# A change to a kernel

A Trainium2 kernel in raw Bass. Each change is traced through the code before it is run; then its result is given, and at the end why.

## The inputs

From the reference program:

~~~python
kernel_name = 'mk_adj_preln_d4_adj_r2_6878c0'
~~~

The reference program's inputs, by name, type and shape:

~~~text
x: float32 [128, 128, 128]
adj: float32 [128, 128, 128]
nodemask: float32 [128, 128]
L0_gnn_weight: float32 [256, 128]
L0_gnn_bias: float32 [128]
L1_gnn_weight: float32 [5, 128, 128]
L1_gnn_w_ih: float32 [384, 128]
L1_gnn_w_hh: float32 [384, 128]
L1_gnn_b_ih: float32 [384]
L1_gnn_b_hh: float32 [384]
L2_gnn_gamma: float32 [128]
L2_gnn_beta: float32 [128]
L2_gnn_W_self: float32 [128, 128]
L2_gnn_W_neigh: float32 [128, 128]
L3_gnn_eps: float32 [1]
L3_gnn_W1: float32 [128, 256]
L3_gnn_b1: float32 [256]
L3_gnn_W2: float32 [256, 128]
L3_gnn_b2: float32 [128]
~~~

## The kernel

This version passes the check below. Parts that the changes do not touch are left out, as marked.

~~~python
from contextlib import ExitStack
import concourse.bass as bass
from concourse import mybir
from concourse.alu_op_type import AluOpType as ALU
F32 = mybir.dt.float32
F16 = mybir.dt.float16
I32 = mybir.dt.int32
ACT = mybir.ActivationFunctionType
AX = mybir.AxisListType.X
P = 128
GRAPHS = 128
GB = 4
RING = 4
NG = GRAPHS // GB
W = GB * P
LAYERS = 5
GATES = 3
LN_EPS = 1e-5
ROW_EPS = 1e-8
SH = 32.0
SW = 256.0
SLOTS = 4
QUAD = LAYERS * SLOTS
STAGGER = QUAD // SLOTS
EMPTY = sum(STAGGER * j // SLOTS for j in range(SLOTS))
RAW_AHEAD, MOMENTS_AHEAD, ROOT_AHEAD, CENTRE_AHEAD, ROWS_AHEAD = 9, 8, 7, 6, 5
NQ = NG // SLOTS
def after(eng, sem, value):
    if not (isinstance(value, int) and value <= 0):
        eng.wait_ge(sem, value)
def staggered(eng, stages):
    head = max(lag for lag, _ in stages) + RING
    head += -head % RING
    def plain(t):
        for lag, stage in stages:
            if 0 <= t - lag < NG:
                stage((t - lag) // RING, (t - lag) % RING)
    for t in range(head):
        plain(t)
    with eng.Fori(0, (NG - head) // RING) as i:
        for u in range(RING):
            for lag, stage in stages:
                k = head + u - lag
                stage(i + k // RING, k % RING)
    for t in range(NG, NG + head - RING):
        plain(t)
def dma_count(q, b, back):
    return (b - back) % RING, 16 * (q + (b - back) // RING + 1)
def cols(tile, g, j=None):
    return tile[:, bass.ds(g * W, W)] if j is None else tile[:, bass.ds(g * W + j * P, P)]
def graphs(ap):
    return ap.rearrange("p (b d) -> p b d", b=GB)
def prepare(nc, c):
    with ExitStack() as ctx:
        sb = lambda name, shape, dt=F32: ctx.enter_context(nc.sbuf_tensor(name, shape, dt))
        sem = lambda name: ctx.enter_context(nc.semaphore(name))
# ... lines 57 to 65 left out
        fold = [ctx.enter_context(nc.psum_tensor(f"fold{l}", [P, W], F32)) for l in range(LAYERS)]
# ... lines 67 to 70 left out
        @block.sync
        def _(sp):
            for dst, src in ((msgT[:], c["msgT_in"].rearrange("l k c -> k l c")), (ihT[:], c["ihT_in"]),
                             (wide[:, LAYERS, :], c["hhT_in"]), (bih[:], c["bih_in"]), (bhh[:], c["bhh_in"]),
                             (c["mask"][:], c["mask_in"])):
                sp.dma_start(dst, src).then_inc(loaded, 16)
        @block.gpsimd
        def _(pool):
            nc.gpsimd.memset(c["ident"][:], 0.0).then_inc(ident0, 1)
            pool.wait_ge(ident0, 1)
            nc.gpsimd.affine_select(out=c["ident"][:], in_=c["ident"][:], compare_op=ALU.not_equal, fill=1.0,
                                    base=0, pattern=[[-1, P]], channel_multiplier=1).then_inc(ident_ok, 1)
            pool.wait_ge(extremes, 2)
            nc.gpsimd.partition_all_reduce(ext_all[:], ext[:], P,
                                           bass.bass_isa.ReduceOp.absmax).then_inc(spread, 1)
        @block.tensor
        def _(pe):
            pe.wait_ge(loaded, 6 * 16)
            for l in range(LAYERS):
                nc.tensor.matmul(fold[l][:, 0:GATES * P], msgT[:, l, :], ihT[:], start=True, stop=True)\
                  .then_inc(folded, 1)
        @block.vector
        def _(dve):
            count = [0]
            def linked(ins):
                count[0] += 1
                ins.then_inc(link, 1)
                dve.wait_ge(link, count[0])
            nc.vector.memset(c["minus_half"][:], -0.5)
            nc.vector.memset(c["ones"][:], 1.0)
            dve.wait_ge(loaded, 6 * 16)
            for l in range(LAYERS):
                dve.wait_ge(folded, l + 1)
                last = nc.vector.tensor_copy(wide[:, l, :], fold[l][:, 0:GATES * P])
            linked(last)
            flat = wide[:].rearrange("p l e -> p (l e)")
            nc.vector.tensor_reduce(ext[:, 0:1], flat, AX, ALU.max).then_inc(extremes, 1)
            nc.vector.tensor_reduce(ext[:, 1:2], flat, AX, ALU.min).then_inc(extremes, 1)
            dve.wait_ge(spread, 1)
            linked(nc.vector.tensor_tensor(top[:, 1:2], ext_all[:, 0:1], ext_all[:, 1:2], ALU.max))
            linked(nc.vector.tensor_scalar(top[:, 2:3].bitcast(I32), top[:, 1:2].bitcast(I32), 0x7F800000, None,
                                           ALU.bitwise_and))
            linked(nc.vector.tensor_scalar(top[:, 0:1], top[:, 2:3], 2.0 ** -60, None, ALU.max))
            linked(nc.vector.reciprocal(top[:, 3:4], top[:, 0:1]))
            linked(nc.vector.tensor_scalar(wscale[:], top[:, 3:4], SW, None, ALU.mult))
            nc.vector.tensor_scalar(c["gscale"][:], top[:, 0:1], 1.0 / (SW * SH), None, ALU.mult)
            nc.vector.tensor_scalar(c["bhn"][:], bhh[:, 2:3], wscale[:], SH, ALU.mult, ALU.mult)
            nc.vector.tensor_tensor(c["brz"][:], bih[:, 0:2], bhh[:, 0:2], ALU.add)
            nc.vector.tensor_copy(c["bin"][:], bih[:, 2:3])
            hi, lo = (c[n][:].rearrange("p l e -> p (l e)") for n in ("w_hi", "w_lo"))
            linked(nc.vector.tensor_scalar(hi, flat, wscale[:], None, ALU.mult))
            nc.vector.scalar_tensor_tensor(lo, flat, wscale[:], hi, ALU.mult, ALU.subtract).then_inc(done, 1)
            dve.wait_ge(done, 1)
def statistics(nc, dve, x_of, stats, stats_done, mv, moments_done, var, var_ready, nth):
    def raw():
        for j in range(GB):
            last = nc.vector.bn_stats(stats[:, j, :], x_of(j))
        last.then_inc(stats_done, 1)
    def moments():
        dve.wait_ge(stats_done, nth)
        nc.vector.nop(nofuse=True)
        for j in range(GB):
            last = nc.vector.bn_aggr(mv[:, j, :], stats[:, j, :])
        last.then_inc(moments_done, 1)
    def variance():
        dve.wait_ge(moments_done, nth)
        nc.vector.tensor_scalar(var, mv[:, :, 1], LN_EPS, None, ALU.add).then_inc(var_ready, 1)
    return raw, moments, variance
def per_node(ap):
    return ap.to_broadcast([P, GB, P])
def layer0(nc, c):
    x, adjT, pattern, sums = c["x"], c["adjT"], c["pattern"], c["sums"]
    with ExitStack() as ctx:
        sb = lambda name, shape, dt=F32: ctx.enter_context(nc.sbuf_tensor(name, shape, dt))
        sem = lambda name: ctx.enter_context(nc.semaphore(name))
        ring = lambda name, n, shape, dt=F32: [sb(f"l0_{name}{b}", shape, dt) for b in range(n)]
        ps = lambda name, shape: ctx.enter_context(nc.psum_tensor(name, shape, F32))
        wcat = sb("l0_wcat", [P, 2, P])
        bias = sb("l0_bias", [P, GB, P])
        adj = ring("adj", RING, [P, GB, P])
        hn = ring("hn", RING, [P, GB, P])
        hT = ring("hT", 2, [P, GB, P])
        aT = ring("aT", 2, [P, GB, P])
        u = ring("u", 2, [P, GB, P + 1])
        pre = ring("pre", 2, [P, GB, P])
        stats = ring("stats", 2, [P, GB, 6])
        mv = ring("mv", 2, [P, GB, 2])
        var = ring("var", 2, [P, GB])
        rstd = ring("rstd", RING, [P, GB])
        rinv = ring("rinv", 2, [P, GB])
        psA, psH = ps("l0_psA", [P, GB, P]), ps("l0_psH", [P, GB, P])
        ps1 = [ps(f"l0_ps1{b}", [P, GB, 2 * P]) for b in range(2)]
        ps2 = ps("l0_ps2", [P, 2, W])
        of_graph = lambda j: ps2[:, j // 2, bass.ds(j % 2 * (P + 1), P + 1)]
        row_part = ps2[:, :, 0:2 * (P + 1)].rearrange("p t (j d) -> p t j d", j=2)[:, :, :, P]
        column_part = ps2[:, 1, W - GB:W]
        w_loaded = sem("l0_w_loaded")
        x_loaded = [sem(f"x_loaded{b}") for b in range(RING)]
        adj_loaded = [sem(f"adj_loaded{b}") for b in range(RING)]
        kept = [sem(f"kept{b}") for b in range(RING)]
        (stats_done, moments_done, var_ready, rstd_ready, centred, rows_ready, pattern_done, rows_turned,
         adj_turned, hT_done, aT_done, first_done, columns_ready, u_done, own_done, columns_done, sums_done,
         ones_set, biased, row_done, rinv_done, second_done, gathered, x_done) = (
            sem("l0_" + n) for n in (
                "stats_done moments_done var_ready rstd_ready centred rows_ready pattern_done rows_turned "
                "adj_turned hT_done aT_done first_done columns_ready u_done own_done columns_done "
                "sums_done ones_set biased row_done rinv_done second_done gathered x_done").split())
        block = ctx.enter_context(nc.Block())
        def at_most_all(count):
            return min(count, NG) if isinstance(count, int) else count
        @block.sync
        def _(sp):
            sp.dma_start(wcat[:], c["l0_w_in"].rearrange("(t k) o -> k t o", t=2)).then_inc(w_loaded, 16)
            sp.dma_start(bias[:], c["l0_b_in"].rearrange("p (b d) -> p b d", b=GB)).then_inc(w_loaded, 16)
            def load(q, b):
                g = RING * q + b
                after(sp, stats_done, g - 3)
                nc.sync.nop(nofuse=True)
                sp.dma_start(graphs(cols(x, g)), c["x_in"][bass.ts(g, GB)].rearrange("b n d -> n b d"))\
                  .then_inc(x_loaded[b], 16)
                after(sp, adj_turned, g - 3)
                after(sp, pattern_done, g - 3)
                nc.sync.nop(nofuse=True)
                sp.dma_start(adj[b][:], c["adj_in"][bass.ts(g, GB)].rearrange("b n d -> n b d"))\
                  .then_inc(adj_loaded[b], 16)
            def keep(q, b):
                g = RING * q + b
                sp.wait_ge(aT_done, g + 1)
                nc.sync.nop(nofuse=True)
                sp.dma_start(graphs(cols(adjT, g)), aT[b % 2][:]).then_inc(kept[b], 16)
            staggered(sp, [(4, keep), (0, load)])
            for b in range(RING):
                sp.wait_ge(kept[b], 16 * NG // RING)
        @block.gpsimd
        def _(pool):
            def centre(q, b):
                g = RING * q + b
                pool.wait_ge(var_ready, g + 1)
                nc.gpsimd.tensor_tensor(rstd[b][:], var[b % 2][:], c["minus_half"][:], ALU.pow)\
                  .then_inc(rstd_ready, 1)
                after(pool, rows_turned, g - 3)
                nc.gpsimd.tensor_tensor(hn[b][:], graphs(cols(x, g)), per_node(mv[b % 2][:, :, 0:1]),
                                        ALU.subtract).then_inc(centred, 1)
            def add_bias(q, b):
                g = RING * q + b
                pool.wait_ge(own_done, g + 1)
                nc.gpsimd.tensor_tensor(pre[b % 2][:], pre[b % 2][:], bias[:], ALU.add).then_inc(biased, 1)
            staggered(pool, [(5, add_bias), (1, centre)])
        @block.vector
        def _(dve):
            def of(q, b):
                g = RING * q + b
                return statistics(nc, dve, lambda j: cols(x, g, j), stats[b % 2], stats_done, mv[b % 2],
                                  moments_done, var[b % 2][:], var_ready, g + 1)
            def raw(q, b):
                g = RING * q + b
                dve.wait_ge(x_loaded[b], dma_count(q, b, 0)[1])
                after(dve, centred, g - 1)
                of(q, b)[0]()
            def binary(q, b):
                g = RING * q + b
                dve.wait_ge(adj_loaded[b], dma_count(q, b, 0)[1])
                nc.vector.tensor_scalar(graphs(cols(pattern, g)), adj[b][:], 0.0, None, ALU.not_equal)\
                  .then_inc(pattern_done, 1)
            def column_sums(q, b):
                g = RING * q + b
                dve.wait_ge(columns_ready, g + 1)
                nc.vector.tensor_copy(sums[:, bass.ds(g * 2 * GB + GB, GB)], column_part)\
                  .then_inc(columns_done, 1)
            def row_sums(q, b):
                g = RING * q + b
                dve.wait_ge(second_done, g + 1)
                dve.wait_ge(columns_ready, at_most_all(g + 3))
                nc.vector.tensor_copy(sums[:, bass.ds(g * 2 * GB, GB)].rearrange("p (t j) -> p t j", t=2),
                                      row_part).then_inc(sums_done, 1)
            def safe_sums(q, b):
                g = RING * q + b
                dve.wait_ge(sums_done, g + 1)
                nc.vector.tensor_scalar(rinv[b % 2][:], sums[:, bass.ds(g * 2 * GB, GB)], ROW_EPS, None, ALU.add)\
                  .then_inc(row_done, 1)
            def inverse(q, b):
                dve.wait_ge(row_done, RING * q + b + 1)
                nc.vector.reciprocal(rinv[b % 2][:], rinv[b % 2][:]).then_inc(rinv_done, 1)
            def gather(q, b):
                g = RING * q + b
                dve.wait_ge(biased, g + 1)
                dve.wait_ge(rinv_done, g + 1)
                for j in range(GB):
                    last = nc.vector.scalar_tensor_tensor(pre[b % 2][:, j, :], of_graph(j)[:, 0:P],
                                                          rinv[b % 2][:, j:j + 1], pre[b % 2][:, j, :],
                                                          ALU.mult, ALU.add)
                last.then_inc(gathered, 1)
            def close(q, b):
                g = RING * q + b
                dve.wait_ge(gathered, g + 1)
                nc.vector.scalar_tensor_tensor(cols(x, g), pre[b % 2][:].rearrange("p b d -> p (b d)"), 0.0,
                                               cols(x, g), ALU.max, ALU.add).then_inc(x_done, 1)
            for b in range(2):
                nc.vector.memset(u[b][:, :, P:P + 1], 1.0).then_inc(ones_set, 1)
            staggered(dve, [(5, row_sums), (1, raw), (5, safe_sums), (1, lambda q, b: of(q, b)[1]()),
                            (5, inverse), (3, column_sums), (1, lambda q, b: of(q, b)[2]()), (5, gather),
                            (1, binary), (5, close)])
            dve.wait_ge(x_done, NG)
        @block.scalar
        def _(act):
            def scale(q, b):
                g = RING * q + b
                act.wait_ge(centred, g + 1)
                act.wait_ge(rstd_ready, g + 1)
                for j in range(GB):
                    last = nc.scalar.activation(hn[b][:, j, :], hn[b][:, j, :], ACT.Copy,
                                                scale=rstd[b][:, j:j + 1])
                last.then_inc(rows_ready, 1)
            def turned(q, b):
                g = RING * q + b
                act.wait_ge(rows_turned, g + 1)
                after(act, first_done, g - 1)
                nc.scalar.activation(hT[b % 2][:], psH[:], ACT.Relu).then_inc(hT_done, 1)
                act.wait_ge(adj_turned, g + 1)
                after(act, second_done, g - 1)
                before, count = dma_count(q, b, 2)
                after(act, kept[before], count)
                nc.scalar.activation(aT[b % 2][:], psA[:], ACT.Copy).then_inc(aT_done, 1)
            def products(q, b):
                g = RING * q + b
                act.wait_ge(first_done, g + 1)
                after(act, second_done, g - 1)
                nc.scalar.activation(u[b % 2][:, :, 0:P], ps1[b % 2][:, :, P:2 * P], ACT.Copy).then_inc(u_done, 1)
                after(act, x_done, g - 1)
                nc.scalar.activation(pre[b % 2][:], ps1[b % 2][:, :, 0:P], ACT.Copy).then_inc(own_done, 1)
            staggered(act, [(2, scale), (3, turned), (4, products)])
            act.wait_ge(own_done, NG)
        @block.tensor
        def _(pe):
            def turn(q, b):
                g = RING * q + b
                pe.wait_ge(adj_loaded[b], dma_count(q, b, 0)[1])
                after(pe, aT_done, g)
                for j in range(GB):
                    last = nc.tensor.transpose(psA[:, j, :], adj[b][:, j, :], c["ident"][:])
                last.then_inc(adj_turned, 1)
                pe.wait_ge(rows_ready, g + 1)
                after(pe, hT_done, g)
                for j in range(GB):
                    last = nc.tensor.transpose(psH[:, j, :], hn[b][:, j, :], c["ident"][:])
                last.then_inc(rows_turned, 1)
            def columns(q, b):
                g = RING * q + b
                pe.wait_ge(adj_loaded[b], dma_count(q, b, 0)[1])
                after(pe, columns_done, g)
                after(pe, gathered, g - 2)
                for j in range(GB):
                    last = nc.tensor.matmul(column_part[:, j:j + 1], adj[b][:, j, :], c["ones"][:],
                                            start=True, stop=True)
                last.then_inc(columns_ready, 1)
            def first(q, b):
                g = RING * q + b
                pe.wait_ge(hT_done, g + 1)
                after(pe, own_done, g - 1)
                for j in range(GB):
                    last = nc.tensor.matmul(ps1[b % 2][:, j, :], hT[b % 2][:, j, :],
                                            wcat[:].rearrange("k t o -> k (t o)"), start=True, stop=True)
                last.then_inc(first_done, 1)
            def second(q, b):
                g = RING * q + b
                pe.wait_ge(u_done, g + 1)
                pe.wait_ge(aT_done, g + 1)
                after(pe, gathered, g)
                pe.wait_ge(columns_done, at_most_all(g + 2))
                for j in range(GB):
                    last = nc.tensor.matmul(of_graph(j), aT[b % 2][:, j, :], u[b % 2][:, j, :],
                                            start=True, stop=True)
                last.then_inc(second_done, 1)
            pe.wait_ge(w_loaded, 32)
            pe.wait_ge(ones_set, 2)
            staggered(pe, [(5, second), (3, columns), (3, turn), (4, first)])
def layer1(nc, c):
    x, pattern, w_hi, w_lo, sums, no_sum = (c[n] for n in "x pattern w_hi w_lo sums no_sum".split())
    R_, Z_, N_ = range(GATES)
    with ExitStack() as ctx:
        sb = lambda name, shape, dt=F32: ctx.enter_context(nc.sbuf_tensor(name, shape, dt))
        sem = lambda name: ctx.enter_context(nc.semaphore(name))
        ps = lambda name: ctx.enter_context(nc.psum_tensor(name, [P, W], F32))
        state = [sb(f"state{j}", [P, W]) for j in range(SLOTS)]
        state_hi = [sb(f"state_hi{j}", [P, W], F16) for j in range(SLOTS)]
        state_lo = [sb(f"state_lo{j}", [P, W], F16) for j in range(SLOTS)]
        node_hi = [sb(f"node_hi{b}", [P, W], F16) for b in range(2)]
        node_lo = [sb(f"node_lo{b}", [P, W], F16) for b in range(2)]
        agg_hi = [sb(f"agg_hi{b}", [P, W], F16) for b in range(2)]
        agg_lo = [sb(f"agg_lo{b}", [P, W], F16) for b in range(2)]
        cand = [sb(f"cand{b}", [P, W]) for b in range(2)]
        zgate = [sb(f"zgate{b}", [P, W]) for b in range(2)]
        diff = sb("diff", [P, W])
        rows = sb("rows", [P, W])
# ... lines 365 to 367 left out
        rstd = sb("l1_rstd", [P, GB])
        psT = [ps(f"psT{b}") for b in range(2)]
        psQ = [ps(f"psQ{b}") for b in range(2)]
        psR, psZ, psI, psH = ps("psR"), ps("psZ"), ps("psI"), ps("psHn")
        (r_ready, z_ready, i_ready, h_ready, r_done, z_done, reset_done, pre_done, n_done, diff_done,
         gated, state_new) = (sem(n) for n in (
# ... lines 374 to 389 left out
        def steps_before(q, k):
            if isinstance(q, int):
                return sum(place(0, p)[0] for p in range(QUAD * q + k))
            return q * QUAD + (k - EMPTY)
# ... lines 394 to 401 left out
        def enters(q, k, by):
            busy, new, group, _ = place(q, k + by)
            return busy and new, group
        @block.tensor
        def _(pe):
            def gate(bank, gate_at, layer, hi, lo, start, stop):
                w_at = bass.ts(gate_at, P)
                nc.tensor.matmul(bank[:], w_hi[:, layer, w_at], hi, start=start, stop=False)
                nc.tensor.matmul(bank[:], w_hi[:, layer, w_at], lo, start=False, stop=False)
                return nc.tensor.matmul(bank[:], w_lo[:, layer, w_at], hi, start=False, stop=stop)
            def turn(bank, src):
                for j in range(GB):
                    last = nc.tensor.transpose(bank[:, bass.ts(j, P)], src[:, bass.ts(j, P)], c["ident"][:])
                return last
            def transposes(q, k):
                busy, new, group, _ = place(q, k)
                b = k % 2
                if new:
                    left = group - SLOTS
                    if not (isinstance(left, int) and left < 0):
                        pe.wait_ge(state_new, steps_before(q, k - SLOTS + 1))
                        pe.wait_ge(node_ready, steps_before(q, k - 1))
                        after(pe, out_done, left - 1)
                        turn(psT[b], state[k % SLOTS]).then_inc(out_turned, 1)
                    if busy:
                        pe.wait_ge(rows_ready, group + 1)
                        after(pe, node_ready, steps_before(q, k))
                        turn(psT[1 - b], rows).then_inc(turned, 1)
                elif busy:
                    pe.wait_ge(state_new, steps_before(q, k - SLOTS + 1))
# ... lines 432 to 436 left out
                    if past == 2 or isinstance(q, int):
                        after(pe, out_done, started - SLOTS + 1)
                    turn(psT[b], state[k % SLOTS]).then_inc(turned, 1)
            def aggregate(q, k):
                busy, _, group, _ = place(q, k)
# ... lines 442 to 446 left out
                for j in range(GB):
                    at = bass.ts(j, P)
                    nc.tensor.matmul(psQ[b][:, at], node_hi[b][:, at], cols(pattern, group, j),
                                     start=True, stop=False)
                    last = nc.tensor.matmul(psQ[b][:, at], node_lo[b][:, at], cols(pattern, group, j),
                                            start=False, stop=True)
                last.then_inc(agg_ready, 1)
# ... lines 454 to 479 left out
        def _(act):
            def node_high(q, k):
                busy, new, group, _ = place(q, k)
                if not busy:
                    return
                b = k % 2
                if new:
                    act.wait_ge(rows_ready, group + 1)
                else:
                    act.wait_ge(turned, steps_before(q, k + 1))
                after(act, agg_ready, steps_before(q, k - 1))
                nc.scalar.activation(node_hi[b][:], rows[:] if new else psT[b][:], ACT.Copy, scale=SH)\
                  .then_inc(node_hi_done, 1)
            def first_state(q, k):
                if enters(q, k, 0)[0]:
                    slot, b = k % SLOTS, k % 2
                    act.wait_ge(turned, steps_before(q, k + 1))
                    nc.scalar.activation(state[slot][:], psT[1 - b][:], ACT.Copy)
                    nc.scalar.activation(state_hi[slot][:], psT[1 - b][:], ACT.Copy, scale=SH)\
                      .then_inc(state_hi_done, 1)
            def aggregate_hi(q, k):
                if place(q, k)[0]:
                    b = k % 2
                    act.wait_ge(agg_ready, steps_before(q, k + 1))
                    after(act, z_ready, steps_before(q, k - 1))
                    nc.scalar.activation(agg_hi[b][:], psQ[b][:], ACT.Copy).then_inc(agg_hi_done, 1)
            def step(q, k):
                busy = place(q, k)[0]
                b = k % 2
                before, this = steps_before(q, k), steps_before(q, k + 1)
                node_high(q, k + 2)
                if busy:
                    act.wait_ge(r_ready, this)
                    after(act, state_new, steps_before(q, k - 1))
                    nc.scalar.activation(cand[b][:], psR[:], ACT.Sigmoid, bias=c["brz"][:, 0:1],
                                         scale=c["gscale"][:]).then_inc(r_done, 1)
                aggregate_hi(q, k + 1)
                if busy:
                    act.wait_ge(z_ready, this)
                    after(act, gated, steps_before(q, k - 1))
                    nc.scalar.activation(zgate[b][:], psZ[:], ACT.Sigmoid, bias=c["brz"][:, 1:2],
                                         scale=c["gscale"][:]).then_inc(z_done, 1)
                first_state(q, k + 2)
                busy3, new3, _, _ = place(q, k + 3)
                if busy3 and not new3:
                    act.wait_ge(state_new, before)
                    slot = (k - 1) % SLOTS
                    nc.scalar.activation(state_hi[slot][:], state[slot][:], ACT.Copy, scale=SH)\
                      .then_inc(state_hi_done, 1)
                if busy:
                    act.wait_ge(pre_done, this)
                    nc.scalar.activation(cand[b][:], cand[b][:], ACT.Tanh, bias=c["bin"][:],
                                         scale=c["gscale"][:]).then_inc(n_done, 1)
            nc.scalar.preload_act_table_set("sigmoid_and_others")
            node_high(0, 0)
            first_state(0, 0)
            aggregate_hi(0, 0)
            quads(act, step)
        @block.gpsimd
        def _(pool):
            def root(group):
                pool.wait_ge(var_ready, group + 1)
                after(pool, rows_ready, group)
                nc.gpsimd.tensor_tensor(rstd[:], var[:], c["minus_half"][:], ALU.pow).then_inc(rstd_ready, 1)
            def centre(q, k, group):
                last_start = steps_before(q, k - STAGGER + 1)
                after(pool, turned, last_start)
                after(pool, node_ready, last_start)
                nc.gpsimd.tensor_tensor(graphs(rows[:]), graphs(cols(x, group)), per_node(mv[:, :, 0:1]),
                                        ALU.subtract).then_inc(centred, 1)
            def root_of_sums(q, part):
                at = sums[:, bass.ds(q * 2 * GB * SLOTS + part * GB, GB)]
                nc.gpsimd.tensor_tensor(at, at, c["minus_half"][:], ALU.pow).then_inc(roots_done, 1)
            def step(q, k):
                busy = place(q, k)[0]
                slot, b = k % SLOTS, k % 2
                before, this = steps_before(q, k), steps_before(q, k + 1)
                if busy:
                    pool.wait_ge(n_done, this)
                    after(pool, state_new, before)
                    nc.gpsimd.tensor_tensor(diff[:], state[slot][:], cand[b][:], ALU.subtract)\
                      .then_inc(diff_done, 1)
                    pool.wait_ge(diff_done, this)
                    pool.wait_ge(z_done, this)
                    nc.gpsimd.tensor_tensor(diff[:], diff[:], zgate[b][:], ALU.mult).then_inc(gated, 1)
                if enters(q, k, ROOT_AHEAD)[0]:
                    root(enters(q, k, ROOT_AHEAD)[1])
                if enters(q, k, CENTRE_AHEAD)[0]:
                    centre(q, k + CENTRE_AHEAD, enters(q, k, CENTRE_AHEAD)[1])
                if k % STAGGER in (1, 2) and k < QUAD:
                    root_of_sums(q, 2 * (k // STAGGER) + k % STAGGER - 1)
            for j in range(2):
                root(j)
                centre(0, STAGGER * j, j)
            pool.wait_ge(sums_safe, 1)
            quads(pool, step)
            pool.wait_ge(roots_done, NQ * 2 * SLOTS)
        @block.vector
        def _(dve):
            def of(group):
                return statistics(nc, dve, lambda j: cols(x, group, j), stats, stats_done, mv,
                                  moments_done, var[:], var_ready, group + 1)
            def raw(group):
                after(dve, moments_done, group)
                of(group)[0]()
            def moments(group):
                after(dve, centred, group)
                raw_, moments_, variance_ = of(group)
                moments_()
                after(dve, rstd_ready, group)
                variance_()
# ... lines 591 to 604 left out
            def state_low(q, k):
                slot = k % SLOTS
                dve.wait_ge(state_hi_done, steps_before(q, k + 1))
                nc.vector.scalar_tensor_tensor(state_lo[slot][:], state[slot][:], SH, state_hi[slot][:],
                                               ALU.mult, ALU.subtract).then_inc(state_ready, 1)
# ... lines 610 to 622 left out
            def update(q, k):
                if place(q, k)[0]:
                    dve.wait_ge(gated, steps_before(q, k + 1))
                    nc.vector.tensor_tensor(state[k % SLOTS][:], cand[k % 2][:], diff[:], ALU.add)\
                      .then_inc(state_new, 1)
            def step(q, k):
# ... lines 629 to 651 left out
                for by, prepare_group in ((RAW_AHEAD, raw), (MOMENTS_AHEAD, moments), (ROWS_AHEAD, make_rows)):
                    if enters(q, k, by)[0]:
                        prepare_group(enters(q, k, by)[1])
            nc.vector.tensor_scalar(no_sum[:], sums[:], 0.0, None, ALU.is_equal).then_inc(no_sum_done, 1)
            raw(0)
            moments(0)
            dve.wait_ge(no_sum_done, 1)
            nc.vector.tensor_tensor(sums[:], sums[:], no_sum[:], ALU.add).then_inc(sums_safe, 1)
            make_rows(0)
            raw(1)
# ... lines 662 to 667 left out
def layer2(nc, c):
    x, adjT, sums = c["x"], c["adjT"], c["sums"]
    with ExitStack() as ctx:
        sb = lambda name, shape, dt=F32: ctx.enter_context(nc.sbuf_tensor(name, shape, dt))
        sem = lambda name: ctx.enter_context(nc.semaphore(name))
        ring = lambda name, n, shape, dt=F32: [sb(f"l2_{name}{b}", shape, dt) for b in range(n)]
        ps = lambda name, shape: ctx.enter_context(nc.psum_tensor(name, shape, F32))
# ... lines 675 to 683 left out
        pre = ring("pre", RING, [P, GB, P])
# ... lines 685 to 694 left out
        ps1 = [ps(f"l2_ps1{b}", [P, GB, 2 * P]) for b in range(2)]
        ps2 = [ps(f"l2_ps2{b}", [P, GB, P]) for b in range(2)]
# ... lines 697 to 706 left out
        @block.sync
        def _(sp):
            sp.dma_start(wcat[:, 0, :], c["l2_ws_in"]).then_inc(w_loaded, 16)
            sp.dma_start(wcat[:, 1, :], c["l2_wn_in"]).then_inc(w_loaded, 16)
            sp.dma_start(gb[:], c["l2_gb_in"]).then_inc(w_loaded, 16)
        @block.gpsimd
        def _(pool):
            def centre(q, b):
                g = RING * q + b
                pool.wait_ge(var_ready, g + 1)
                after(pool, xn_ready, g - 3)
                nc.gpsimd.tensor_tensor(rstd[b][:], var[b % 2][:], c["minus_half"][:], ALU.pow)\
                  .then_inc(rstd_ready, 1)
                nc.gpsimd.tensor_tensor(rows[b][:], graphs(cols(x, g)), per_node(mv[b % 2][:, :, 0:1]),
                                        ALU.subtract).then_inc(centred, 1)
            def root2(q, b):
                g = RING * q + b
                pool.wait_ge(var2_ready, g + 1)
                nc.gpsimd.tensor_tensor(rstd2[b][:], var2[b % 2][:], c["minus_half"][:], ALU.pow)\
                  .then_inc(rstd2_ready, 1)
            def scale_adj(q, b):
                g = RING * q + b
                after(pool, second_done, g - 1)
                inner = sums[:, bass.ds(g * 2 * GB, GB)].rearrange("p (j o) -> p j o", o=1)
                nc.gpsimd.tensor_tensor(aS[b % 2][:], graphs(cols(adjT, g)), per_node(inner), ALU.mult)\
                  .then_inc(aS_ready, 1)
            def add(q, b):
                g = RING * q + b
                pool.wait_ge(soft_done, g + 1)
                nc.gpsimd.tensor_tensor(graphs(cols(x, g)), graphs(cols(x, g)), soft[b][:], ALU.add)\
                  .then_inc(x_done, 1)
            pool.wait_ge(w_ready, 1)
            staggered(pool, [(8, add), (3, scale_adj), (0, centre), (1, root2)])
            pool.wait_ge(x_done, NG)
        @block.vector
        def _(dve):
            def of_x(q, b):
                g = RING * q + b
                return statistics(nc, dve, lambda j: cols(x, g, j), stats[b % 2], stats_done, mv[b % 2],
                                  moments_done, var[b % 2][:], var_ready, g + 1)
            def of_h(q, b):
                return statistics(nc, dve, lambda j: rows[b][:, j, :], stats2[b % 2], stats2_done, mv2[b],
                                  moments2_done, var2[b % 2][:], var2_ready, RING * q + b + 1)
            def raw(q, b):
                after(dve, centred, RING * q + b - 1)
                of_x(q, b)[0]()
            def raw2(q, b):
                g = RING * q + b
                dve.wait_ge(rows_ready, g + 1)
                after(dve, rstd2_ready, g - 1)
                of_h(q, b)[0]()
            def norm(q, b):
                g = RING * q + b
                dve.wait_ge(rstd2_ready, g + 1)
                after(dve, xn_turned, g - 1)
                for j in range(GB):
                    last = nc.vector.tensor_scalar(xn[b % 2][:, j, :], rows[b][:, j, :], mv2[b][:, j, 0:1],
                                                   rstd2[b][:, j:j + 1], ALU.subtract, ALU.mult)
                last.then_inc(xn_ready, 1)
            def outer(q, b):
                g = RING * q + b
                dve.wait_ge(second_done, g + 1)
                dve.wait_ge(own_done, g + 1)
                for j in range(GB):
                    last = nc.vector.scalar_tensor_tensor(pre[b][:, j, :], ps2[b % 2][:, j, :],
                                                          sums[:, bass.ds(g * 2 * GB + GB + j, 1)],
                                                          own[b][:, j, :], ALU.mult, ALU.add)
                last.then_inc(pre_done, 1)
            def finish(q, b):
                g = RING * q + b
                dve.wait_ge(log_done, g + 1)
                flat = lambda tile: tile[:].rearrange("p b d -> p (b d)")
                nc.vector.scalar_tensor_tensor(flat(soft[b]), flat(pre[b]), 0.0, flat(soft[b]),
                                               ALU.max, ALU.add).then_inc(soft_done, 1)
            dve.wait_ge(w_loaded, 48)
            nc.vector.tensor_tensor(wcat[:, 0, :], wcat[:, 0, :], wcat[:, 1, :], ALU.add)
            nc.vector.tensor_scalar(has_sum[:], c["no_sum"][:], -1.0, 1.0, ALU.mult, ALU.add).then_inc(w_link, 1)
            dve.wait_ge(w_link, 1)
            nc.vector.tensor_tensor(sums[:], sums[:], has_sum[:], ALU.mult).then_inc(w_link, 1)
            dve.wait_ge(w_link, 2)
            outer_part = sums[:].rearrange("p (g t j) -> p g t j", t=2, j=GB)[:, :, 1, :]
            nc.vector.tensor_scalar(outer_part, outer_part, -1.0, None, ALU.mult).then_inc(w_ready, 1)
            dve.wait_ge(w_ready, 1)
            staggered(dve, [(7, finish), (0, raw), (2, norm), (0, lambda q, b: of_x(q, b)[1]()), (5, outer),
                            (0, lambda q, b: of_x(q, b)[2]()), (1, raw2), (1, lambda q, b: of_h(q, b)[1]()),
                            (1, lambda q, b: of_h(q, b)[2]())])
        @block.scalar
        def _(act):
            def scale(q, b):
                g = RING * q + b
                act.wait_ge(centred, g + 1)
                act.wait_ge(rstd_ready, g + 1)
                for j in range(GB):
                    last = nc.scalar.activation(rows[b][:, j, :], rows[b][:, j, :], ACT.Relu,
                                                scale=rstd[b][:, j:j + 1])
                last.then_inc(rows_ready, 1)
            def turned(q, b):
                g = RING * q + b
                act.wait_ge(xn_turned, g + 1)
                after(act, first_done, g - 1)
                nc.scalar.activation(xnT[b % 2][:], psX[b % 2][:], ACT.Identity, bias=gb[:, 1:2],
                                     scale=gb[:, 0:1]).then_inc(xnT_done, 1)
            def products(q, b):
                g = RING * q + b
                act.wait_ge(first_done, g + 1)
                after(act, second_done, g - 1)
                nc.scalar.activation(u[b % 2][:], ps1[b % 2][:, :, P:2 * P], ACT.Copy).then_inc(u_done, 1)
                after(act, pre_done, g - 3)
                nc.scalar.activation(own[b][:], ps1[b % 2][:, :, 0:P], ACT.Copy).then_inc(own_done, 1)
            def magnitude(q, b):
                g = RING * q + b
                act.wait_ge(pre_done, g + 1)
                after(act, x_done, g - 3)
                nc.scalar.activation(soft[b][:], pre[b][:], ACT.Abs).then_inc(abs_done, 1)
            def exponential(q, b):
                act.wait_ge(abs_done, RING * q + b + 1)
                nc.scalar.activation(soft[b][:], soft[b][:], ACT.Exp, scale=-1.0).then_inc(exp_done, 1)
            def logarithm(q, b):
                act.wait_ge(exp_done, RING * q + b + 1)
                nc.scalar.activation(soft[b][:], soft[b][:], ACT.Ln, bias=1.0).then_inc(log_done, 1)
            nc.scalar.preload_act_table_set("natural_log_exp_and_others")
            act.wait_ge(w_loaded, 48)
            staggered(act, [(6, magnitude), (1, scale), (6, exponential), (3, products), (6, logarithm),
                            (2, turned)])
        @block.tensor
        def _(pe):
            def turn(q, b):
                g = RING * q + b
                pe.wait_ge(xn_ready, g + 1)
                after(pe, xnT_done, g - 1)
                for j in range(GB):
                    last = nc.tensor.transpose(psX[b % 2][:, j, :], xn[b % 2][:, j, :], c["ident"][:])
                last.then_inc(xn_turned, 1)
            def first(q, b):
                g = RING * q + b
                pe.wait_ge(xnT_done, g + 1)
                after(pe, own_done, g - 1)
                for j in range(GB):
                    last = nc.tensor.matmul(ps1[b % 2][:, j, :], xnT[b % 2][:, j, :],
                                            wcat[:].rearrange("k t o -> k (t o)"), start=True, stop=True)
                last.then_inc(first_done, 1)
            def second(q, b):
                g = RING * q + b
                pe.wait_ge(u_done, g + 1)
                pe.wait_ge(aS_ready, g + 1)
                after(pe, pre_done, g - 1)
                for j in range(GB):
                    last = nc.tensor.matmul(ps2[b % 2][:, j, :], aS[b % 2][:, j, :], u[b % 2][:, j, :],
                                            start=True, stop=True)
                last.then_inc(second_done, 1)
            pe.wait_ge(w_ready, 1)
            staggered(pe, [(4, second), (3, first), (2, turn)])
def layer3(nc, c):
    x, adjT = c["x"], c["adjT"]
    HID = 2
    with ExitStack() as ctx:
        sb = lambda name, shape, dt=F32: ctx.enter_context(nc.sbuf_tensor(name, shape, dt))
        sem = lambda name: ctx.enter_context(nc.semaphore(name))
        ring = lambda name, n, shape, dt=F32: [sb(f"l3_{name}{b}", shape, dt) for b in range(n)]
        ps = lambda name, shape: ctx.enter_context(nc.psum_tensor(name, shape, F32))
# ... lines 867 to 891 left out
        @block.sync
        def _(sp):
            for dst, src in ((w1[:], c["l3_w1_in"].rearrange("k (t o) -> k t o", t=HID)),
                             (w2[:], c["l3_w2_in"].rearrange("(t k) o -> k t o", t=HID)),
                             (b1[:], c["l3_b1_in"]), (b2[:], c["l3_b2_in"].rearrange("p (b d) -> p b d", b=GB)),
                             (eps1[:], c["l3_eps_in"])):
                sp.dma_start(dst, src).then_inc(w_loaded, 16)
            def store(q, b):
                g = RING * q + b
                sp.wait_ge(out_ready, g + 1)
                sp.dma_start(c["out"][bass.ts(g, GB)].rearrange("b n d -> n b d"), out[b][:])\
                  .then_inc(stored[b], 16)
            staggered(sp, [(0, store)])
            for b in range(RING):
                sp.wait_ge(stored[b], 16 * NG // RING)
        @block.gpsimd
        def _(pool):
            def root(q, b):
                g = RING * q + b
                pool.wait_ge(var_ready, g + 1)
                nc.gpsimd.tensor_tensor(rstd[b][:], var[b % 2][:], c["minus_half"][:], ALU.pow)\
                  .then_inc(rstd_ready, 1)
            def loops(q, b):
                g = RING * q + b
                after(pool, mixed, g - 3)
                nc.gpsimd.tensor_tensor(aI[b][:], graphs(cols(adjT, g)), self_loop[:], ALU.add)\
                  .then_inc(aI_ready, 1)
            def bias(q, b):
                g = RING * q + b
                pool.wait_ge(summed, g + 1)
                nc.gpsimd.tensor_tensor(out[b][:], out[b][:], b2[:], ALU.add).then_inc(out_ready, 1)
            pool.wait_ge(loop_ready, GB)
            staggered(pool, [(7, bias), (0, root), (1, loops)])
        @block.vector
        def _(dve):
            def of_x(q, b):
                g = RING * q + b
                return statistics(nc, dve, lambda j: cols(x, g, j), stats[b % 2], stats_done, mv[b],
                                  moments_done, var[b % 2][:], var_ready, g + 1)
            def raw(q, b):
                after(dve, rstd_ready, RING * q + b - 1)
                of_x(q, b)[0]()
            def norm(q, b):
                g = RING * q + b
                dve.wait_ge(rstd_ready, g + 1)
                after(dve, mixed, g - 3)
                for j in range(GB):
                    last = nc.vector.tensor_scalar(rows[b][:, j, :], cols(x, g, j), mv[b][:, j, 0:1],
                                                   rstd[b][:, j:j + 1], ALU.subtract, ALU.mult)
                last.then_inc(normed, 1)
            def clip(q, b):
                dve.wait_ge(normed, RING * q + b + 1)
                nc.vector.tensor_scalar(rows[b][:], rows[b][:], 0.0, None, ALU.max).then_inc(rows_ready, 1)
            def finish(q, b):
                g = RING * q + b
                dve.wait_ge(projected, g + 1)
                before, count = dma_count(q, b, RING)
                after(dve, stored[before], count)
                nc.vector.tensor_tensor(out[b][:], psO[b % 2][:], graphs(cols(x, g)), ALU.add)\
                  .then_inc(summed, 1)
            dve.wait_ge(w_loaded, 5 * 16)
            nc.vector.tensor_scalar(eps1[:], eps1[:], 1.0, None, ALU.add).then_inc(eps_ready, 1)
            dve.wait_ge(eps_ready, 1)
            for j in range(GB):
                nc.vector.tensor_scalar(self_loop[:, j, :], c["ident"][:], eps1[:], None, ALU.mult)\
                  .then_inc(loop_ready, 1)
            staggered(dve, [(0, raw), (1, norm), (0, lambda q, b: of_x(q, b)[1]()), (1, clip), (6, finish),
                            (0, lambda q, b: of_x(q, b)[2]())])
        @block.scalar
        def _(act):
            def mixed_rows(q, b):
                g = RING * q + b
                act.wait_ge(mixed, g + 1)
                after(act, hidden, g - 1)
                nc.scalar.activation(gT[b % 2][:], psG[b % 2][:], ACT.Copy).then_inc(gT_done, 1)
            def hidden_rows(q, b):
                g = RING * q + b
                act.wait_ge(hidden, g + 1)
                after(act, projected, g - 1)
                for t in range(HID):
                    last = nc.scalar.activation(hid[b % 2][:, t, :], psA[b % 2][:, t, :], ACT.Relu,
                                                bias=b1[:, t:t + 1])
                last.then_inc(hid_done, 1)
            act.wait_ge(w_loaded, 5 * 16)
            staggered(act, [(3, hidden_rows), (2, mixed_rows)])
        @block.tensor
        def _(pe):
            def mix(q, b):
                g = RING * q + b
                pe.wait_ge(rows_ready, g + 1)
                pe.wait_ge(aI_ready, g + 1)
                after(pe, gT_done, g - 1)
                for j in range(GB):
                    last = nc.tensor.matmul(psG[b % 2][:, bass.ts(j, P)], rows[b][:, j, :], aI[b][:, j, :],
                                            start=True, stop=True)
                last.then_inc(mixed, 1)
            def hide(q, b):
                g = RING * q + b
                pe.wait_ge(gT_done, g + 1)
                after(pe, hid_done, g - 1)
                for t in range(HID):
                    last = nc.tensor.matmul(psA[b % 2][:, t, :], w1[:, t, :], gT[b % 2][:], start=True, stop=True)
                last.then_inc(hidden, 1)
            def project(q, b):
                g = RING * q + b
                pe.wait_ge(hid_done, g + 1)
                after(pe, summed, g - 1)
                for j in range(GB):
                    for t in range(HID):
                        last = nc.tensor.matmul(psO[b % 2][:, j, :], hid[b % 2][:, t, bass.ts(j, P)], w2[:, t, :],
                                                start=(t == 0), stop=(t == HID - 1))
                last.then_inc(projected, 1)
            pe.wait_ge(w_loaded, 5 * 16)
            staggered(pe, [(5, project), (3, hide), (2, mix)])
def gnn_stack_kernel(nc, c):
    with ExitStack() as ctx:
        sb = lambda name, shape, dt=F32: ctx.enter_context(nc.sbuf_tensor(name, shape, dt))
        c["x"] = sb("x", [P, NG * W])
        c["adjT"] = sb("adjT", [P, NG * W])
        c["sums"] = sb("sums", [P, NG * 2 * GB])
# ... lines 1012 to 1015 left out
        c["ones"] = sb("ones", [P, 1])
# ... lines 1017 to 1022 left out
        with nc.sbuf_tensor("pattern", [P, NG * W], F16) as c["pattern"]:
# ... lines 1024 to 1028 left out
def kernel(**inputs):
# ... lines 1030 to 1034 left out
    spread = lambda v: np.ascontiguousarray(np.broadcast_to(np.tile(v, GB), (P, W)))
# ... lines 1036 to 1049 left out
    c = {n: nc.dram_tensor(n, v.shape, mybir.dt.from_np(v.dtype), kind="ExternalInput").ap()
         for n, v in arrays.items()}
    c["out"] = nc.dram_tensor("out", (GRAPHS, P, P), F32, kind="ExternalOutput").ap()
# ... lines 1053 to 1056 left out
~~~

## The check

Each version is built for the chip and then run in the instruction-level simulator with its race detector on. The run must end, and the outputs must be finite and agree with the reference within bounds. A version can fail by a data race, a semaphore race, a deadlock, NaN or inf, wrong values, a read of memory that it has not written, or a refusal by the build. The simulator fills memory that was never written with NaN and refuses most reads of bytes that still belong to an earlier tile.

## Change 1, to the kernel above

~~~diff
--- before.py
+++ after.py
@@ -159,11 +159,11 @@
         rstd = ring("rstd", RING, [P, GB])
         rinv = ring("rinv", 2, [P, GB])
         psA, psH = ps("l0_psA", [P, GB, P]), ps("l0_psH", [P, GB, P])
-        ps1 = [ps(f"l0_ps1{b}", [P, GB, 2 * P]) for b in range(2)]
-        ps2 = ps("l0_ps2", [P, 2, W])
-        of_graph = lambda j: ps2[:, j // 2, bass.ds(j % 2 * (P + 1), P + 1)]
-        row_part = ps2[:, :, 0:2 * (P + 1)].rearrange("p t (j d) -> p t j d", j=2)[:, :, :, P]
-        column_part = ps2[:, 1, W - GB:W]
+        ps1 = ps("l0_ps1", [P, GB, 2 * P])
+        ps2 = [ps(f"l0_ps2{b}", [P, 2, W]) for b in range(2)]
+        of_graph = lambda b, j: ps2[b % 2][:, j // 2, bass.ds(j % 2 * (P + 1), P + 1)]
+        row_part = lambda b: ps2[b % 2][:, :, 0:2 * (P + 1)].rearrange("p t (j d) -> p t j d", j=2)[:, :, :, P]
+        column_part = lambda b: ps2[b % 2][:, 1, W - GB:W]
         w_loaded = sem("l0_w_loaded")
         x_loaded = [sem(f"x_loaded{b}") for b in range(RING)]
         adj_loaded = [sem(f"adj_loaded{b}") for b in range(RING)]
@@ -235,14 +235,14 @@
             def column_sums(q, b):
                 g = RING * q + b
                 dve.wait_ge(columns_ready, g + 1)
-                nc.vector.tensor_copy(sums[:, bass.ds(g * 2 * GB + GB, GB)], column_part)\
+                nc.vector.tensor_copy(sums[:, bass.ds(g * 2 * GB + GB, GB)], column_part(b))\
                   .then_inc(columns_done, 1)
             def row_sums(q, b):
                 g = RING * q + b
                 dve.wait_ge(second_done, g + 1)
                 dve.wait_ge(columns_ready, at_most_all(g + 3))
                 nc.vector.tensor_copy(sums[:, bass.ds(g * 2 * GB, GB)].rearrange("p (t j) -> p t j", t=2),
-                                      row_part).then_inc(sums_done, 1)
+                                      row_part(b)).then_inc(sums_done, 1)
             def safe_sums(q, b):
                 g = RING * q + b
                 dve.wait_ge(sums_done, g + 1)
@@ -256,7 +256,7 @@
                 dve.wait_ge(biased, g + 1)
                 dve.wait_ge(rinv_done, g + 1)
                 for j in range(GB):
-                    last = nc.vector.scalar_tensor_tensor(pre[b % 2][:, j, :], of_graph(j)[:, 0:P],
+                    last = nc.vector.scalar_tensor_tensor(pre[b % 2][:, j, :], of_graph(b, j)[:, 0:P],
                                                           rinv[b % 2][:, j:j + 1], pre[b % 2][:, j, :],
                                                           ALU.mult, ALU.add)
                 last.then_inc(gathered, 1)
@@ -267,9 +267,9 @@
                                                cols(x, g), ALU.max, ALU.add).then_inc(x_done, 1)
             for b in range(2):
                 nc.vector.memset(u[b][:, :, P:P + 1], 1.0).then_inc(ones_set, 1)
-            staggered(dve, [(5, row_sums), (1, raw), (5, safe_sums), (1, lambda q, b: of(q, b)[1]()),
-                            (5, inverse), (3, column_sums), (1, lambda q, b: of(q, b)[2]()), (5, gather),
-                            (1, binary), (5, close)])
+            staggered(dve, [(5, row_sums), (3, column_sums), (5, safe_sums), (1, raw), (5, inverse),
+                            (1, lambda q, b: of(q, b)[1]()), (5, gather),
+                            (1, lambda q, b: of(q, b)[2]()), (1, binary), (5, close)])
             dve.wait_ge(x_done, NG)
         @block.scalar
         def _(act):
@@ -295,9 +295,9 @@
                 g = RING * q + b
                 act.wait_ge(first_done, g + 1)
                 after(act, second_done, g - 1)
-                nc.scalar.activation(u[b % 2][:, :, 0:P], ps1[b % 2][:, :, P:2 * P], ACT.Copy).then_inc(u_done, 1)
+                nc.scalar.activation(u[b % 2][:, :, 0:P], ps1[:, :, P:2 * P], ACT.Copy).then_inc(u_done, 1)
                 after(act, x_done, g - 1)
-                nc.scalar.activation(pre[b % 2][:], ps1[b % 2][:, :, 0:P], ACT.Copy).then_inc(own_done, 1)
+                nc.scalar.activation(pre[b % 2][:], ps1[:, :, 0:P], ACT.Copy).then_inc(own_done, 1)
             staggered(act, [(2, scale), (3, turned), (4, products)])
             act.wait_ge(own_done, NG)
         @block.tensor
@@ -316,34 +316,31 @@
                 last.then_inc(rows_turned, 1)
             def columns(q, b):
                 g = RING * q + b
-                pe.wait_ge(adj_loaded[b], dma_count(q, b, 0)[1])
-                after(pe, columns_done, g)
-                after(pe, gathered, g - 2)
-                for j in range(GB):
-                    last = nc.tensor.matmul(column_part[:, j:j + 1], adj[b][:, j, :], c["ones"][:],
+                after(pe, columns_done, g - 1)
+                for j in range(GB):
+                    last = nc.tensor.matmul(column_part(b)[:, j:j + 1], adj[b][:, j, :], c["ones"][:],
                                             start=True, stop=True)
                 last.then_inc(columns_ready, 1)
             def first(q, b):
                 g = RING * q + b
                 pe.wait_ge(hT_done, g + 1)
-                after(pe, own_done, g - 1)
-                for j in range(GB):
-                    last = nc.tensor.matmul(ps1[b % 2][:, j, :], hT[b % 2][:, j, :],
+                after(pe, own_done, g)
+                for j in range(GB):
+                    last = nc.tensor.matmul(ps1[:, j, :], hT[b % 2][:, j, :],
                                             wcat[:].rearrange("k t o -> k (t o)"), start=True, stop=True)
                 last.then_inc(first_done, 1)
             def second(q, b):
                 g = RING * q + b
                 pe.wait_ge(u_done, g + 1)
-                pe.wait_ge(aT_done, g + 1)
-                after(pe, gathered, g)
-                pe.wait_ge(columns_done, at_most_all(g + 2))
-                for j in range(GB):
-                    last = nc.tensor.matmul(of_graph(j), aT[b % 2][:, j, :], u[b % 2][:, j, :],
+                after(pe, gathered, g - 1)
+                pe.wait_ge(columns_done, g + 1)
+                for j in range(GB):
+                    last = nc.tensor.matmul(of_graph(b, j), aT[b % 2][:, j, :], u[b % 2][:, j, :],
                                             start=True, stop=True)
                 last.then_inc(second_done, 1)
             pe.wait_ge(w_loaded, 32)
             pe.wait_ge(ones_set, 2)
-            staggered(pe, [(5, second), (3, columns), (3, turn), (4, first)])
+            staggered(pe, [(3, turn), (5, second), (3, columns), (4, first)])
 def layer1(nc, c):
     x, pattern, w_hi, w_lo, sums, no_sum = (c[n] for n in "x pattern w_hi w_lo sums no_sum".split())
     R_, Z_, N_ = range(GATES)
~~~

### Trace

1. The hunks in order, layer0 only.
   - Allocation: `ps1` goes from two tensors to one. `ps2` goes from one to two, with `of_graph`, `row_part` and `column_part` taking `b`.
   - DVE `column_sums`, `row_sums`, `gather`: now address `ps2[b % 2]`.
   - DVE schedule: `column_sums` moves to second place and `raw`, moments and variance move later.
   - ACT `products`: reads the single `ps1`.
   - PE `columns`: loses its `adj_loaded` wait and its `gathered, g - 2` wait; `columns_done, g` becomes `g - 1`.
   - PE `first`: `own_done, g - 1` becomes `g`.
   - PE `second`: loses `aT_done`; `gathered, g` becomes `g - 1`; `columns_done` goes from `at_most_all(g + 2)` to `g + 1`.
   - PE schedule: from second, columns, turn, first to turn, second, columns, first.

2. PSUM space. psA and psH are 4*128*4 = 2048 B each, one bank apiece. The new `ps1` is 4*256*4 = 4096 B, two banks. Each `ps2` is 2*512*4 = 4096 B, so four banks for the pair. 1+1+2+4 = 8 banks, as before (1+1+4+2). Each `of_graph` slice spans at most columns 0..257 of one bank, and column sums sit in columns 508..511 of the second bank. No output crosses a bank.

3. Single `ps1`. Does `first(g)` overwrite what ACT still reads? It waits `own_done >= g`, so `products(g-1)` has finished its second copy. The u copy stands earlier on ACT, whose queue is strict FIFO. For g=1, `own_done >= 1` means group 0 was evacuated. Closed by `after(pe, own_done, g)`.

4. Double `ps2`, column part. `columns(g)` writes bank 1 of `ps2[g%2]`.
   - Last reader of those columns: `column_sums(g-2)`, covered by `columns_done >= g-1`.
   - For g=2 that is value 1, so group 0 has been read.
   - Other DVE readers of that bank are `row_sums(g-2)` and `gather(g-2)`. `row_sums(g-2)` waits `columns_ready >= g+1`, so it starts only after `columns(g)`, and `gather(g-2)` follows it.
   - `gather(g-4)` is covered by `second(g-2)`, which stands just before `columns(g)` in the same trip and waits `gathered >= g-3`.
   
   The removed `gathered, g - 2` wait is therefore not needed for this bank.

5. `second(g)` writes both banks of `ps2[g%2]`. `gathered >= g-1` covers `gather(g-2)`, and `columns_done >= g+1` covers the DVE read of `column_sums(g)`. `column_sums(g+2)` waits `columns_ready >= g+3`, which is incremented after `second(g)`, since matmuls complete in program order. With g=31, `columns_done >= 32` is reachable. `row_sums(31)` is capped at 32. At the end `row_sums(30)` waits min(33,32)=32, satisfied by `columns(31)`, which ran at t=34 before `second(30)` at t=35. No PSUM conflict remains here.

6. `start=True` of `columns(g+2)` lands in a bank holding the finished products of `second(g)`. It clears has_written bits, not data, and no group there accumulates across instructions. The data survives for `gather(g)`.

7. `second` without `aT_done`. `u_done >= g+1` comes from `products(g)` at ACT t=g+4, whereas `turned(g)` ran at t=g+3 on the same FIFO queue. aT is complete by then. Closed.

8. `columns` without `adj_loaded`. In every trip `turn(g)` (lag 3) now stands before `columns(g)` (lag 3) and waits `adj_loaded[b]` at `dma_count(q, b, 0)[1]`. The read-after-load side holds.

9. What frees `adj[b]` for the next load? The SP code is `after(sp, adj_turned, g - 3)`, `after(sp, pattern_done, g - 3)`, then the DMA into `adj[b]`. The readers of `adj[b]` are `turn`, `columns` and `binary`. Under the old order, `columns(g)` stood before `turn(g)` on PE, so `adj_turned` also certified `columns`. Under the new order the increment of `adj_turned` comes before `columns(g)` is issued. Does another wait cover it?

10. Concrete trip, load of group 4 into `adj[0]`. SP at t=4 waits `keep(0)`: `aT_done >= 1`; `stats_done >= 1`; `adj_turned >= 1`; `pattern_done >= 1`. PE at t=3 runs turn(0), which increments `adj_turned` to 1, and then columns(0), which reads `adj[0]`. `turned(0)` on ACT waits `rows_turned >= 1` and `adj_turned >= 1`, nothing after turn(0). `pattern_done` 1 comes from DVE t=1, `stats_done` 1 likewise. None of these follows columns(0).

11. Middle trip, load(12) at t=12 into `adj[0]`. `keep(8)` needs `aT_done >= 9`: `turned(8)` waits `second_done >= 7`, that is second(6). On PE at t=11 the order is turn(8), second(6), columns(8). So even this chain stops one stage before columns(8). `kept` for the aT ring concerns group 6 and adds nothing. `adj_turned >= 9` is turn(8). `pattern_done >= 9` and `stats_done >= 9` are DVE t=9 stages, whose earlier PE waits on `columns_ready` reach only group 6 (`column_sums(6)` and `row_sums(4)`, both wanting 7). Nothing orders columns(8)'s read of `adj[0]` with the DMA write of group 12. Last load, 31: the same with columns(27).

12. Could timing hide it? Once turn has finished, columns needs only four narrow matmuls, whereas a DMA takes about 2 µs by the Trainium skill's DMA page, so values might come out right. However, the ordering consists only of the semaphore waits above, and a race detector judges those. This is an unordered write after read in SBUF on all 28 reloading groups.

13. Deadlock check of the new orders. turn(g) at t=g+3 needs `aT_done >= g` (turned(g-1), needing second(g-3), PE t=g+2) and `rows_ready` g+1 (scale(g), ACT t=g+2). turned(g) needs second(g-2), whose needs are products(g-2), gather(g-4) and column_sums(g-2), all in earlier trips. DVE row_sums(g-2) at t=g+3 needs columns(g), whose wait is column_sums(g-2) at DVE t=g+1. DVE's delayed `raw` feeds centre only one trip's worth of groups ahead, and add_bias(g-2) on Pool at t=g+3 needs products(g-2) at t=g+2. No cycle appears.

14. DVE reorder: `raw`, moments and variance keep their relative order, with `centred, g - 1` kept. Pool's `add_bias` needs nothing from the same trip's row stages, and it stands before `centre` on Pool. Fine.

15. Weighing: the PSUM rearrangement closes everywhere. The only fault is the moved `turn`, which makes `adj_turned` release `adj[b]` before `columns` reads it. It is met first at load(4). The forecast is a data race report on `adj[0]` between the PE matmul read and the DMA write.

Verdict before the run: it fails with a data race (chance of passing: 6 in 100).

### Result

The version failed with a data race.

~~~text
RaceCondition: Single-core race (core 0)
WRITE(l0_adj0) without proper synchronization with prior op READ(l0_adj0) which is PE instruction #14, but this WRITE is only synchronized with PE instructions through #13. The current op is SDMA packets on HWDGE queue of SP (qSPDynamicHW) engines 0,1,2,3,4,5,6,7,8,9,10,11,12,13,14,15 (#18 on engine 0).
Prior Instruction I-1548 :  PE Matmult out=[dt.float32@l0_ps20_set+1020:[[1024, 128], [1, 1]]] in=[dt.float32@ones_set:[[1, 128], [1, 1]], dt.float32@l0_adj0_set:[[512, 128], [1, 128]]] start_tensor_calc=True stop_tensor_calc=True tile_size=(128, 128) tile_position=(0, 0) 
Current Instruction I-157 :  SP DMACopy out=[dt.float32@l0_adj0_set:[[512, 128], [128, 4], [1, 128]]] in=[dt.float32@adj_in_set+262144:[[128, 128], [16384, 4], [1, 128]]] queue=qSPDynamicHW mode=Copy oob_is_err=True cce_op=AluOpType.bypass single_packet=False ant_dge_precooked=True  update:S[adj_loaded0]+=16
~~~

## Trying a fix

Step 9 found it. READ #14 is the first matmul of columns(0), after five folds and eight transposes of turn(0). WRITE(l0_adj0) is load(4), synchronized only through #13. The load must wait for `columns_ready`, which follows both turn and columns on PE.

~~~diff
--- before.py
+++ after.py
@@ -189,5 +189,5 @@
                 sp.dma_start(graphs(cols(x, g)), c["x_in"][bass.ts(g, GB)].rearrange("b n d -> n b d"))\
                   .then_inc(x_loaded[b], 16)
-                after(sp, adj_turned, g - 3)
+                after(sp, columns_ready, g - 3)
                 after(sp, pattern_done, g - 3)
                 nc.sync.nop(nofuse=True)
~~~

For load(g), `columns_ready >= g - 3` certifies columns(g-4), and turn(g-4) stands earlier on PE, so both PE readers are covered; `pattern_done` still covers binary. PE alone increments the semaphore, in order, and the highest count awaited is 28 of 32. columns(g-4) needs second(g-6) and column_sums(g-6), which rest only on loads up to g-4, so no cycle appears. A different hidden fault in the reordered stages is the remaining, small risk. Chance of passing: 93 in 100.

The patched version passed the check.

The patched version passed, which confirms that this wait closes the race and that the PSUM changes bring no fault in the simulator; it was not run on a chip. The patch cures the fault and gives up a load's start before `columns(g-4)`. "The load must wait for `columns_ready`" is too strong: the old PE order (`second`, `columns`, `turn`, `first`), with the `adj_loaded` wait of `columns`, would also do by the waits in the code, but takes back part of the change; it was not run.

## Why change 1 failed

A write to a buffer must be ordered after every reader of its old data. Here the writer is a DMA and the readers are on PE and DVE, so only waits can give that order. Before the change, `columns` stood ahead of `turn` on PE, and the Trainium skill's TensorE page says matmuls complete in program order, so `adj_turned` covered both. The hazard is also real on a chip: the column sums of group g could take data of group g + 4, which is loaded into the same buffer. Whether timing would expose it was not run.

The trace in hindsight. The forecast was right. Step 9 decided it by asking what `adj_turned` still certifies once `turn` precedes `columns`, and step 10 followed every wait of the load, `keep(0)`'s included. Recounted, steps 10 and 11 hold, as do the 28 reloads of step 12 (groups 4 to 31). Step 12's timing remark is loose: from group 2 on, `second(g-2)` with its own waits and four wider matmuls stands between `turn(g)` and `columns(g)`, so "only four narrow matmuls" after `turn` holds for groups 0 and 1 alone. The load waits for `second(g-2)` as well, through `keep(g)` and `turned(g)` (step 11), so the four narrow matmuls are what can still be open when the load starts. The verdict did not rest on the remark. The pass of the patched version, with only the load's wait changed, supports the closures on PSUM banks, the dropped `aT_done` and `adj_loaded` waits and the absence of a deadlock (steps 3 to 8 and 13), in the simulator only.

To carry over. When stages are reordered on an engine, list the waits elsewhere that use one stage's semaphore to free a shared buffer, and check that the stage is still the buffer's last reader on that engine, or that another wait covers the later reader.
